# A change to a kernel

A Trainium2 kernel in raw Bass. Each change is traced through the code before it is run; then its result is given, and at the end why.

## The inputs

From the reference program:

~~~python
kernel_name = 'mk_rec_standalone_d1_rec_r8_8d88cc'
_drawn_inputs = setup_inputs
def setup_inputs(seed: int=0):
    np.random.seed(seed)
    _w = jnp.asarray
    def _rec_inputs():
        import jax
        import jax.numpy as jnp
        _rk = jax.random.key(seed)
        r_x = -0.000125008 + 0.999885 * jax.random.normal(jax.random.fold_in(_rk, 1), (2048, 32, 64), jnp.float32)
        return r_x
    r_x = _rec_inputs()
    def _L0_rec_setup():
        import jax, jax.numpy as jnp
        import numpy as np
        B, N_FEAT, D = (2048, 32, 64)
        HID1, HID2, HOF = (1024, 512, 64)
        OUT = 1
        N_PAIRS = N_FEAT * (N_FEAT - 1) // 2
        EPS = 1e-05
        def _batchnorm(h, g, beta):
            m = jnp.mean(h, axis=0)
            v = jnp.var(h, axis=0)
            return g * (h - m) * jax.lax.rsqrt(v + EPS) + beta
        _IU, _JU = np.triu_indices(N_FEAT, k=1)
        key = jax.random.key(seed)
        ks = jax.random.split(key, 16)
        s = 0.02
        return {'x': jax.random.normal(ks[0], (B, N_FEAT, D), dtype=jnp.float32), 'W1': jax.random.normal(ks[1], (N_FEAT * D, HID1), dtype=jnp.float32) * s, 'b1': jnp.zeros((HID1,), jnp.float32), 'g1': jnp.ones((HID1,), jnp.float32), 'beta1': jnp.zeros((HID1,), jnp.float32), 'W2': jax.random.normal(ks[2], (HID1, HID2), dtype=jnp.float32) * s, 'b2': jnp.zeros((HID2,), jnp.float32), 'g2': jnp.ones((HID2,), jnp.float32), 'beta2': jnp.zeros((HID2,), jnp.float32), 'W3': jax.random.normal(ks[3], (HID2, HOF), dtype=jnp.float32) * s, 'b3': jnp.zeros((HOF,), jnp.float32), 'Wc': jax.random.normal(ks[4], (HOF + N_PAIRS, OUT), dtype=jnp.float32) * s, 'bc': jnp.zeros((OUT,), jnp.float32)}
    _L0_rec_all = _L0_rec_setup()
    _L0_rec_in = {k: v for k, v in _L0_rec_all.items() if k in ('W1', 'b1', 'g1', 'beta1', 'W2', 'b2', 'g2', 'beta2', 'W3', 'b3', 'Wc', 'bc')}
    del _L0_rec_all
    return {'r_x': r_x, 'L0_rec_W1': _L0_rec_in['W1'], 'L0_rec_b1': _L0_rec_in['b1'], 'L0_rec_g1': _L0_rec_in['g1'], 'L0_rec_beta1': _L0_rec_in['beta1'], 'L0_rec_W2': _L0_rec_in['W2'], 'L0_rec_b2': _L0_rec_in['b2'], 'L0_rec_g2': _L0_rec_in['g2'], 'L0_rec_beta2': _L0_rec_in['beta2'], 'L0_rec_W3': _L0_rec_in['W3'], 'L0_rec_b3': _L0_rec_in['b3'], 'L0_rec_Wc': _L0_rec_in['Wc'], 'L0_rec_bc': _L0_rec_in['bc']}
def setup_inputs(seed=0):
    import zlib
    import numpy as np
    out = dict(_drawn_inputs(seed))
    spreads = {'L0_rec_b1': (0.0, 2.0),
     'L0_rec_g1': (1.0, 0.6),
     'L0_rec_beta1': (0.0, 2.0),
     'L0_rec_b2': (0.0, 2.0),
     'L0_rec_g2': (1.0, 0.6),
     'L0_rec_beta2': (0.0, 0.8),
     'L0_rec_b3': (0.0, 2.0)}
    factors = {'L0_rec_W1': 2.777, 'L0_rec_W2': 2.77, 'L0_rec_W3': 2.716}
    for name, (base, spread) in spreads.items():
        noise = np.random.default_rng([zlib.crc32(name.encode()), seed]).standard_normal(out[name].shape)
        drawn = base * np.exp(spread * noise) if base else spread * noise
        out[name] = jnp.asarray(drawn.astype(out[name].dtype))
    for name, factor in factors.items():
        out[name] = (out[name] * factor).astype(out[name].dtype)
    return out
~~~

## The kernel

This version passes the check below.

~~~python
import concourse.bass as bass
from concourse import mybir
from contextlib import ExitStack
FP32 = mybir.dt.float32
FP32R = mybir.dt.float32r
ALU = mybir.AluOpType
ACT = mybir.ActivationFunctionType
AX = mybir.AxisListType
P = 128
B, NF, D = 2048, 32, 64
F = NF * D
H1, H2, HO = 1024, 512, 64
EPS = 1e-5
NT = 512
TILES = B // NT
KT = F // P
DK = P // NF
HALF = H1 // 2
MT = HALF // P
K2 = H1 // P
M2 = H2 // P
XT_SLOTS = 8
HL_SLOTS = 4
W_STAGE = 4
BLKS = NT // 32
COLS = B // P
LAG = 5
def build(nc, x, W1, b1, g1, beta1, W2, b2, g2, beta2, W3, b3, Wc, bc, out):
    ctx = ExitStack()
    with ctx:
        def sb(name, shape, dt=FP32):
            return ctx.enter_context(nc.sbuf_tensor(name, shape, dt))
        def sem(name):
            return ctx.enter_context(nc.semaphore(name))
        w_hl = sb("w_hl", [P, KT, 2, HALF], FP32R)
        x_hl = sb("x_hl", [P, HL_SLOTS, 2, NT], FP32R)
        xT = sb("xT", [P, XT_SLOTS, NT])
        x_raw = sb("x_raw", [P, BLKS, NT])
        h1 = sb("h1", [P, K2, TILES, NT])
        w_raw = sb("w_raw", [P, W_STAGE, HALF])
        h2 = x_raw[:, :, :].rearrange("p (m n) c -> p m n c", m=M2)
        pair_sum = h1[:, K2 - 1, :, :]
        pair_prod = h1[:, K2 - 2, :, :]
        ident = sb("ident", [P, P])
        ones = sb("ones", [P, P])
        c_raw = sb("c_raw", [P, NF])
        c_mask = sb("c_mask", [P, DK])
        c_full = sb("c_full", [P, NF, DK])
        c_hl = sb("c_hl", [P, 2, P], FP32R)
        NPAR = 3 * K2 + 3 * M2
        par_rows = sb("par_rows", [NPAR, P])
        par = sb("par", [P, NPAR])
        b1_c, g1_c, be1_c = (par[:, i * K2:(i + 1) * K2] for i in range(3))
        b2_c, g2_c, be2_c = (par[:, 3 * K2 + i * M2:3 * K2 + (i + 1) * M2] for i in range(3))
        w3 = sb("w3", [P, M2, HO])
        w3p = sb("w3p", [P, HO])
        wc_b = sb("wc_b", [P, HO])
        b3_b = sb("b3_b", [P, HO])
        bc_b = sb("bc_b", [P, 1])
        w3c = sb("w3c", [P, M2])
        k3 = sb("k3", [P, 1])
        kc = sb("kc", [P, 1])
        st1 = sb("st1", [P, K2, TILES, 6])
        st2 = sb("st2", [P, M2, TILES, 6])
        mv1 = sb("mv1", [P, K2, 2])
        mv2 = sb("mv2", [P, M2, 2])
        ve = sb("ve", [P, K2])
        sd = sb("sd", [P, K2])
        r0 = sb("r0", [P, K2])
        nt = sb("nt", [P, K2])
        a1 = sb("a1", [P, K2])
        c1 = sb("c1", [P, K2])
        b2f = sb("b2f", [P, M2])
        a2 = sb("a2", [P, M2])
        v2 = sb("v2", [P, M2])
        s2 = sb("s2", [P, M2])
        s2s = sb("s2s", [P, 1])
        y_pair = sb("y_pair", [P, COLS])
        y_sb = sb("y_sb", [P, COLS])
        ps = [ctx.enter_context(nc.psum_tensor(f"ps{i}", [P, NT], FP32)) for i in range(8)]
        ps_y, ps_m = ps[6], ps[7]
        ps_par = ps_m[:, 0:NPAR]
        ps_b2 = ps_m[:, 64:64 + M2]
        ps_k = ps_m[:, 96:97]
        x_loaded = sem("x_loaded")
        w_loaded = [sem(f"w_loaded{i}") for i in range(W_STAGE)]
        w2b_loaded = sem("w2b_loaded")
        c_loaded = sem("c_loaded")
        par_loaded = sem("par_loaded")
        l3_loaded = sem("l3_loaded")
        y_stored = sem("y_stored")
        pool_set = sem("pool_set")
        par_turned = sem("par_turned")
        par_ready = sem("par_ready")
        c_split = sem("c_split")
        c_built = sem("c_built")
        turned = sem("turned")
        x_hi = sem("x_hi")
        x_lo = sem("x_lo")
        w_hi = sem("w_hi")
        w_lo = sem("w_lo")
        pe_steps = sem("pe_steps")
        m_done = sem("m_done")
        prod_done = sem("prod_done")
        sum_done = sem("sum_done")
        h1_ready = sem("h1_ready")
        st1_done = sem("st1_done")
        yp_done = sem("yp_done")
        yp_saved = sem("yp_saved")
        ve_ready = sem("ve_ready")
        sd_ready = sem("sd_ready")
        a1_ready = sem("a1_ready")
        w2_hi = sem("w2_hi")
        w2_lo = sem("w2_lo")
        h_hi = sem("h_hi")
        h_lo = sem("h_lo")
        pe_steps2 = sem("pe_steps2")
        b2_done = sem("b2_done")
        b2_ready = sem("b2_ready")
        m2_done = sem("m2_done")
        h2_ready = sem("h2_ready")
        v2_ready = sem("v2_ready")
        s2_ready = sem("s2_ready")
        y_done = sem("y_done")
        y_ready = sem("y_ready")
        dve_chain = sem("dve_chain")
        x_v = x.rearrange("(g j c) i d -> c g j (i d)", g=4, j=32)
        w1_v = W1.rearrange("(i t e) n -> t i e n", t=KT, e=DK)
        steps = TILES * KT
        VE = [K2 // 2, K2 // 2, M2 - 1, 1]
        block = ctx.enter_context(nc.Block())
        @block.sync
        def _(sp):
            def load_x(n):
                for q in range(4):
                    for cc in range(4):
                        src = x_v[n * 4 + cc, :, :, q * NT:(q + 1) * NT].rearrange("g j f -> j g f")
                        sp.dma_start(x_raw[32 * q:32 * q + 32, 4 * cc:4 * cc + 4, :], src).then_inc(x_loaded, 16)
            def load_w1(s, k):
                if s or k >= W_STAGE:
                    sp.wait_ge(w_hi, s * KT + k - W_STAGE + 1)
                    sp.wait_ge(w_lo, s * KT + k - W_STAGE + 1)
                sp.dma_start(w_raw[:, k % W_STAGE, :],
                             w1_v[k, :, :, s * HALF:(s + 1) * HALF]).then_inc(w_loaded[k % W_STAGE], 16)
            for s in range(2):
                if s:
                    sp.wait_ge(turned, steps)
                load_x(0)
                for k in range(KT):
                    load_w1(s, k)
                with sp.Fori(1, TILES) as n:
                    sp.wait_ge(turned, n * KT + s * steps)
                    load_x(n)
            for k in range(K2 // 2):
                sp.wait_ge(w_hi, KT + KT - W_STAGE + k + 1)
                sp.wait_ge(w_lo, KT + KT - W_STAGE + k + 1)
                sp.dma_start(w_raw[:, k, :], W2[k * P:(k + 1) * P, :]).then_inc(w_loaded[k], 16)
            sp.wait_ge(x_hi, 2 * steps)
            sp.wait_ge(x_lo, 2 * steps)
            sp.dma_start(xT[:, 0:K2 // 2, :],
                         W2[H1 // 2:H1, :].rearrange("(k p) n -> p k n", p=P)).then_inc(w2b_loaded, 16)
            sp.wait_ge(y_ready, 1)
            sp.dma_start(out.rearrange("(p c) o -> p (c o)", c=COLS), y_sb[:, :]).then_inc(y_stored, 16)
            sp.wait_ge(y_stored, 16)
        @block.gpsimd
        def _(pool):
            pool.memset(c_raw[:, :], 0.0).then_inc(pool_set, 1)
            pool.memset(ident[:, :], 0.0).then_inc(pool_set, 1)
            pool.memset(ones[:, :], 1.0).then_inc(pool_set, 1)
            pool.wait_ge(pool_set, 3)
            pool.affine_select(out=ident[:, :], in_=ident[:, :], compare_op=ALU.not_equal, fill=1.0, base=0,
                               pattern=[[-1, P]], channel_multiplier=1).then_inc(pool_set, 1)
            for s in range(2):
                for k in range(KT):
                    pool.wait_ge(w_loaded[k % W_STAGE], 16 * (s * KT // W_STAGE + k // W_STAGE + 1))
                    pool.wait_ge(w_hi, s * KT + k + 1)
                    if s:
                        pool.wait_ge(pe_steps, steps - KT + k + 1)
                    pool.tensor_tensor(w_hl[:, k, 1, :], w_raw[:, k % W_STAGE, :],
                                       w_hl[:, k, 0, :].bitcast(FP32), ALU.subtract).then_inc(w_lo, 1)
        @block.scalar
        def _(act):
            act.wait_ge(pool_set, 3)
            for i in range(NF - 1):
                at = HO + i * (2 * NF - i - 1) // 2
                src = Wc[at:at + NF - 1 - i, :].rearrange("a o -> o a").to_broadcast([DK, NF - 1 - i])
                act.dma_start(c_raw[DK * i:DK * i + DK, i + 1:NF], src).then_inc(c_loaded, 16)
            for i, v in enumerate((b1, g1, beta1)):
                act.dma_start(par_rows[i * K2:(i + 1) * K2, :],
                              v.rearrange("(m p) -> m p", p=P)).then_inc(par_loaded, 16)
            for i, v in enumerate((b2, g2, beta2)):
                act.dma_start(par_rows[3 * K2 + i * M2:3 * K2 + (i + 1) * M2, :],
                              v.rearrange("(m p) -> m p", p=P)).then_inc(par_loaded, 16)
            act.dma_start(w3[:, :, :], W3.rearrange("(m p) h -> p m h", p=P)).then_inc(l3_loaded, 16)
            act.dma_start(wc_b[:, :], Wc[0:HO, :].rearrange("a o -> o a").to_broadcast([P, HO])).then_inc(l3_loaded, 16)
            act.dma_start(b3_b[:, :], b3.rearrange("(o a) -> o a", o=1).to_broadcast([P, HO])).then_inc(l3_loaded, 16)
            act.dma_start(bc_b[:, :], bc.rearrange("(o a) -> o a", o=1).to_broadcast([P, 1])).then_inc(l3_loaded, 16)
            act.wait_ge(c_built, 1)
            act.copy(c_hl[:, 0, :], c_full[:, :, :].rearrange("p j e -> p (j e)")).then_inc(c_split, 1)
            def hi_of_w1(s, k):
                act.wait_ge(w_loaded[k % W_STAGE], 16 * (s * KT // W_STAGE + k // W_STAGE + 1))
                if s:
                    act.wait_ge(pe_steps, steps - KT + k + 1)
                act.copy(w_hl[:, k, 0, :], w_raw[:, k % W_STAGE, :]).then_inc(w_hi, 1)
            def hi_of_x(u, k, first):
                act.wait_ge(turned, u * KT + k + 1)
                if not (first and k < HL_SLOTS):
                    act.wait_ge(pe_steps, u * KT + k - HL_SLOTS + 1)
                act.copy(x_hl[:, k % HL_SLOTS, 0, :], xT[:, k % XT_SLOTS, :]).then_inc(x_hi, 1)
            def relu1(s, u, n):
                for m in range(MT):
                    if m < MT - 1:
                        act.wait_ge(m_done, (u - 1) * (MT - 1) + m + 1)
                    else:
                        act.wait_ge(pe_steps, u * KT)
                    act.activation(h1[:, s * MT + m, n, :], ps[m][:, :], ACT.Relu,
                                   bias=b1_c[:, s * MT + m:s * MT + m + 1]).then_inc(h1_ready, 1)
            for s in range(2):
                for k in range(KT):
                    if s and k == HL_SLOTS - 1:
                        relu1(0, TILES, TILES - 1)
                    hi_of_w1(s, k)
                    hi_of_x(s * TILES, k, s == 0)
                with act.Fori(1, TILES) as n:
                    u = n + s * TILES
                    for k in range(KT):
                        if k == HL_SLOTS - 1:
                            if s == 0:
                                act.wait_ge(par_ready, 1)
                            else:
                                act.wait_ge(yp_saved, 1)
                            relu1(s, u, n - 1)
                        hi_of_x(u, k, False)
            def root(n):
                act.wait_ge(ve_ready, n + 1)
                act.activation(sd[:, 0:VE[n]], ve[:, 0:VE[n]], ACT.Sqrt).then_inc(sd_ready, 1)
            def hi_of_w2(k):
                act.wait_ge(a1_ready, 1 + k // (K2 // 2))
                if k < K2 // 2:
                    act.wait_ge(w_loaded[k], 16 * (2 * KT // W_STAGE + 1))
                    act.wait_ge(pe_steps, 2 * steps - KT + K2)
                    src = w_raw[:, k, :]
                else:
                    act.wait_ge(w2b_loaded, 16)
                    src = xT[:, k - K2 // 2, :]
                act.activation(w_hl[:, k, 0, :], src, ACT.Copy, scale=a1[:, k:k + 1]).then_inc(w2_hi, 1)
            def hi_of_h1(n, k, first):
                if first:
                    act.wait_ge(pe_steps, 2 * steps - KT + K2 + k + 1)
                    if k >= K2 // 2:
                        act.wait_ge(h1_ready, 2 * TILES * MT)
                else:
                    act.wait_ge(pe_steps2, (n - 1) * K2 + k + 1)
                act.copy(w_hl[:, K2 + k, 0, :], h1[:, k, n, :]).then_inc(h_hi, 1)
            def relu2(n):
                for m in range(M2):
                    if m < M2 - 1:
                        act.wait_ge(m2_done, n * (M2 - 1) + m + 1)
                    else:
                        act.wait_ge(pe_steps2, (n + 1) * K2)
                    act.activation(h2[:, m, n, :], ps[m][:, :], ACT.Relu, bias=b2f[:, m:m + 1]).then_inc(h2_ready, 1)
            root(0)
            for k in range(K2 // 2):
                hi_of_w2(k)
            for k in range(K2 // 2):
                hi_of_h1(0, k, True)
            relu1(1, 2 * TILES, TILES - 1)
            for k in range(K2 // 2, K2):
                hi_of_h1(0, k, True)
            root(1)
            for k in range(K2 // 2, K2):
                hi_of_w2(k)
            act.wait_ge(b2_ready, 1)
            with act.Fori(1, TILES) as n:
                for k in range(K2):
                    if k == K2 - 1:
                        relu2(n - 1)
                    hi_of_h1(n, k, False)
            for m in range(M2):
                act.wait_ge(m2_done, (TILES - 1) * (M2 - 1) + m + 1)
                act.activation(h2[:, m, TILES - 1, :], ps[m][:, :], ACT.Relu, bias=b2f[:, m:m + 1]).then_inc(h2_ready, 1)
                if m >= M2 - 2:
                    root(m - M2 + 4)
        @block.tensor
        def _(pe):
            pe.wait_ge(pool_set, 4)
            pe.wait_ge(par_loaded, 96)
            pe.transpose(ps_par, par_rows[:, :], ident[0:NPAR, 0:NPAR]).then_inc(par_turned, 1)
            def three(acc, w_hi_ap, w_lo_ap, x_hi_ap, x_lo_ap, start, stop):
                pe.matmul(acc, w_hi_ap, x_hi_ap, start=start, stop=False)
                pe.matmul(acc, w_hi_ap, x_lo_ap, start=False, stop=False)
                return pe.matmul(acc, w_lo_ap, x_hi_ap, start=False, stop=stop)
            def step1(s, u, k, first_in_sweep):
                hi, lo = x_hl[:, k % HL_SLOTS, 0, :], x_hl[:, k % HL_SLOTS, 1, :]
                pe.wait_ge(x_hi, u * KT + k + 1)
                pe.wait_ge(x_lo, u * KT + k + 1)
                if first_in_sweep:
                    pe.wait_ge(w_hi, s * KT + k + 1)
                    pe.wait_ge(w_lo, s * KT + k + 1)
                for m in range(MT):
                    if k == 0 and not (s == 0 and first_in_sweep):
                        pe.wait_ge(h1_ready, (u - 1) * MT + m + 1)
                    cols = slice(m * P, (m + 1) * P)
                    mm = three(ps[m][:, :], w_hl[:, k, 0, cols], w_hl[:, k, 1, cols], hi, lo, k == 0, k == KT - 1)
                    if k == KT - 1 and m < MT - 1:
                        mm.then_inc(m_done, 1)
                if s == 0:
                    if first_in_sweep and k == 0:
                        pe.wait_ge(c_split, 2)
                    if not (first_in_sweep and k < 2):
                        pe.wait_ge(prod_done, u * KT + k - 1)
                    mm = three(ps[4 + k % 2][:, :], c_hl[:, 0, :], c_hl[:, 1, :], hi, lo, True, True)
                mm.then_inc(pe_steps, 1)
            for s in range(2):
                for k in range(KT):
                    step1(s, s * TILES, k, True)
                    if s and k == 7:
                        pe.wait_ge(sum_done, TILES * (KT - 1))
                        for c in range(COLS):
                            mm = pe.matmul(ps_y[:, c:c + 1], pair_sum[:, c // 4, (c % 4) * P:(c % 4 + 1) * P],
                                           ones[:, 0:1], start=True, stop=True)
                        mm.then_inc(yp_done, 1)
                with pe.Fori(1, TILES) as n:
                    for k in range(KT):
                        step1(s, n + s * TILES, k, False)
            def step2(n, k, first, m_from=0, m_to=M2):
                pe.wait_ge(h_hi, n * K2 + k + 1)
                pe.wait_ge(h_lo, n * K2 + k + 1)
                if first:
                    pe.wait_ge(w2_hi, k + 1)
                    pe.wait_ge(w2_lo, k + 1)
                for m in range(m_from, m_to):
                    if k == 0:
                        if first:
                            pe.wait_ge(h1_ready, (2 * TILES - 1) * MT + m + 1)
                        else:
                            pe.wait_ge(h2_ready, (n - 1) * M2 + m + 1)
                    cols = slice(m * P, (m + 1) * P)
                    mm = three(ps[m][:, :], w_hl[:, k, 0, cols], w_hl[:, k, 1, cols],
                               w_hl[:, K2 + k, 0, :], w_hl[:, K2 + k, 1, :], k == 0, k == K2 - 1)
                    if k == K2 - 1 and (m < M2 - 1 or m_from):
                        mm.then_inc(m2_done, 1)
                    elif m == M2 - 1 and not m_from:
                        mm.then_inc(pe_steps2, 1)
            for k in range(K2):
                step2(0, k, True)
                if k == K2 // 2:
                    pe.wait_ge(a1_ready, 2)
                    for m in range(M2):
                        for kk in range(K2):
                            w = w_raw[:, kk, m * P:(m + 1) * P] if kk < K2 // 2 else \
                                xT[:, kk - K2 // 2, m * P:(m + 1) * P]
                            mm = pe.matmul(ps_b2[:, m:m + 1], w, c1[:, kk:kk + 1], start=(kk == 0), stop=(kk == K2 - 1))
                    mm.then_inc(b2_done, 1)
            with pe.Fori(1, TILES - 1) as n:
                for k in range(K2):
                    step2(n, k, False)
            for m in range(M2):
                for k in range(K2):
                    step2(TILES - 1, k, False, m, m + 1)
            pe.wait_ge(yp_saved, 1)
            for m in range(M2):
                pe.wait_ge(v2_ready, 1 if m < M2 - 1 else 2)
                for c in range(COLS):
                    mm = pe.matmul(ps_y[:, c:c + 1], h2[:, m, c // 4, (c % 4) * P:(c % 4 + 1) * P], v2[:, m:m + 1],
                                   start=(m == 0 and c == 0), stop=(m == M2 - 1), skip_group_check=True)
            mm.then_inc(y_done, 1)
            pe.wait_ge(s2_ready, 1)
            pe.matmul(ps_k, ones[:, :], s2s[:, :], start=True, stop=True).then_inc(y_done, 1)
        @block.vector
        def _(dve):
            chain = [0]
            def link(ins):
                chain[0] += 1
                ins.then_inc(dve_chain, 1)
                dve.wait_ge(dve_chain, chain[0])
            dve.wait_ge(pool_set, 4)
            link(dve.tensor_reduce(c_mask[:, :], ident[:, :].rearrange("p (i e) -> p e i", e=DK), AX.X, ALU.max))
            dve.wait_ge(c_loaded, 16 * (NF - 1))
            for e in range(DK):
                last = dve.tensor_scalar(c_full[:, :, e], c_raw[:, :], c_mask[:, e:e + 1], None, ALU.mult)
            last.then_inc(c_built, 1)
            dve.wait_ge(c_split, 1)
            dve.tensor_tensor(c_hl[:, 1, :], c_full[:, :, :].rearrange("p j e -> p (j e)"),
                              c_hl[:, 0, :].bitcast(FP32), ALU.subtract).then_inc(c_split, 1)
            def turn(u, k, first):
                if k == 0:
                    dve.wait_ge(x_loaded, (u + 1) * 256)
                if not (first and k < XT_SLOTS):
                    dve.wait_ge(x_hi, u * KT + k - XT_SLOTS + 1)
                dve.transpose(xT[:, k % XT_SLOTS, :],
                              x_raw[:, :, :].rearrange("p b (i d) -> p b i d", d=D)[:, :, :, DK * k:DK * k + DK]
                              ).then_inc(turned, 1)
            def lo_of_x(u, k, first):
                dve.wait_ge(x_hi, u * KT + k + 1)
                if not (first and k < HL_SLOTS):
                    dve.wait_ge(pe_steps, u * KT + k - HL_SLOTS + 1)
                dve.tensor_tensor(x_hl[:, k % HL_SLOTS, 1, :], xT[:, k % XT_SLOTS, :],
                                  x_hl[:, k % HL_SLOTS, 0, :].bitcast(FP32), ALU.subtract).then_inc(x_lo, 1)
            def product(n, k):
                dve.wait_ge(pe_steps, n * KT + k + 1)
                dst = pair_sum[:, n, :] if k == 0 else pair_prod[:, k % 4, :]
                dve.tensor_tensor(dst, ps[4 + k % 2][:, :], xT[:, k % XT_SLOTS, :], ALU.mult).then_inc(prod_done, 1)
            def add_up(n, k):
                dve.wait_ge(prod_done, n * KT + k + 1)
                if k >= 2:
                    dve.wait_ge(sum_done, n * (KT - 1) + k - 1)
                dve.tensor_tensor(pair_sum[:, n, :], pair_sum[:, n, :], pair_prod[:, k % 4, :],
                                  ALU.add).then_inc(sum_done, 1)
            def stats1(s, u, n, m):
                dve.wait_ge(h1_ready, (u - 1) * MT + m + 1)
                dve.bn_stats(st1[:, s * MT + m, n, :], h1[:, s * MT + m, n, :]).then_inc(st1_done, 1)
            def steps_of(s, u, n, first, pairs_before, pairs_now):
                for k in range(KT):
                    turn(u, k, first and s == 0)
                    if k >= 1:
                        lo_of_x(u, k - 1, first and s == 0)
                    elif not (first and s == 0):
                        lo_of_x(u - 1, KT - 1, False)
                    if k < LAG and pairs_before:
                        product(n - 1, KT + k - LAG)
                    if k <= LAG and pairs_before:
                        add_up(n - 1, KT + k - LAG - 1)
                    if k >= LAG and pairs_now:
                        product(n, k - LAG)
                    if k >= LAG + 2 and pairs_now:
                        add_up(n, k - LAG - 1)
                    if not (first and s == 0) and HL_SLOTS + 1 <= k < HL_SLOTS + 1 + MT:
                        if first:
                            stats1(s - 1, u, TILES - 1, k - HL_SLOTS - 1)
                        else:
                            stats1(s, u, n - 1, k - HL_SLOTS - 1)
            def fold_scale(g, be, mv, a, c, lo, hi, batch):
                w = hi - lo
                dve.tensor_scalar(ve[:, 0:w], mv[:, lo:hi, 1], EPS, None, ALU.add).then_inc(ve_ready, 1)
                dve.wait_ge(sd_ready, batch + 1)
                link(dve.reciprocal(r0[:, 0:w], sd[:, 0:w]))
                link(dve.tensor_tensor(nt[:, 0:w], r0[:, 0:w], r0[:, 0:w], ALU.mult))
                link(dve.tensor_tensor(nt[:, 0:w], nt[:, 0:w], ve[:, 0:w], ALU.mult))
                link(dve.tensor_scalar(nt[:, 0:w], nt[:, 0:w], -0.5, 1.5, ALU.mult, ALU.add))
                link(dve.tensor_tensor(nt[:, 0:w], nt[:, 0:w], r0[:, 0:w], ALU.mult))
                link(dve.tensor_tensor(a[:, lo:hi], nt[:, 0:w], g[:, lo:hi], ALU.mult))
                link(dve.tensor_tensor(nt[:, 0:w], mv[:, lo:hi, 0], a[:, lo:hi], ALU.mult))
                return dve.tensor_tensor(c[:, lo:hi], be[:, lo:hi], nt[:, 0:w], ALU.subtract)
            def lo_of_w2(k):
                dve.wait_ge(w2_hi, k + 1)
                src = w_raw[:, k, :] if k < K2 // 2 else xT[:, k - K2 // 2, :]
                dve.scalar_tensor_tensor(w_hl[:, k, 1, :], src, a1[:, k:k + 1], w_hl[:, k, 0, :].bitcast(FP32),
                                         ALU.mult, ALU.subtract).then_inc(w2_lo, 1)
            def lo_of_h1(n, k):
                dve.wait_ge(h_hi, n * K2 + k + 1)
                dve.tensor_tensor(w_hl[:, K2 + k, 1, :], h1[:, k, n, :], w_hl[:, K2 + k, 0, :].bitcast(FP32),
                                  ALU.subtract).then_inc(h_lo, 1)
            for s in range(2):
                steps_of(s, s * TILES, TILES if s else 0, True, s == 1, s == 0)
                if s == 0:
                    dve.wait_ge(par_turned, 1)
                    dve.tensor_copy(par[:, :], ps_par).then_inc(par_ready, 1)
                    dve.wait_ge(l3_loaded, 64)
                    for m in range(M2):
                        link(dve.tensor_tensor(w3p[:, :], w3[:, m, :], wc_b[:, :], ALU.mult))
                        link(dve.tensor_reduce(w3c[:, m:m + 1], w3p[:, :], AX.X, ALU.add))
                    link(dve.tensor_tensor(w3p[:, :], b3_b[:, :], wc_b[:, :], ALU.mult))
                    link(dve.tensor_reduce(k3[:, :], w3p[:, :], AX.X, ALU.add))
                    link(dve.tensor_tensor(k3[:, :], k3[:, :], bc_b[:, :], ALU.add))
                else:
                    dve.wait_ge(yp_done, 1)
                    dve.tensor_copy(y_pair[:, :], ps_y[:, 0:COLS]).then_inc(yp_saved, 1)
                with dve.Fori(1, TILES) as n:
                    steps_of(s, n + s * TILES, n, False, s == 0, s == 0)
            lo_of_x(2 * TILES - 1, KT - 1, False)
            dve.wait_ge(st1_done, TILES * MT)
            for m in range(MT):
                link(dve.bn_aggr(mv1[:, m, :], st1[:, m, :, :].rearrange("p t s -> p (t s)")))
            fold_scale(g1_c, be1_c, mv1, a1, c1, 0, MT, 0).then_inc(a1_ready, 1)
            for k in range(K2 // 2):
                lo_of_w2(k)
            for k in range(K2 // 2):
                lo_of_h1(0, k)
            for m in range(MT):
                stats1(1, 2 * TILES, TILES - 1, m)
            dve.wait_ge(st1_done, 2 * TILES * MT)
            for m in range(MT, K2):
                link(dve.bn_aggr(mv1[:, m, :], st1[:, m, :, :].rearrange("p t s -> p (t s)")))
            fold_scale(g1_c, be1_c, mv1, a1, c1, MT, K2, 1).then_inc(a1_ready, 1)
            for k in range(K2 // 2, K2):
                lo_of_w2(k)
                lo_of_h1(0, k)
            dve.wait_ge(b2_done, 1)
            dve.tensor_tensor(b2f[:, :], ps_b2, b2_c, ALU.add).then_inc(b2_ready, 1)
            def stats2(n, m):
                dve.wait_ge(h2_ready, n * M2 + m + 1)
                return dve.bn_stats(st2[:, m, n, :], h2[:, m, n, :])
            with dve.Fori(1, TILES) as n:
                for k in range(K2 - 1):
                    lo_of_h1(n, k)
                for m in range(M2):
                    stats2(n - 1, m)
                lo_of_h1(n, K2 - 1)
            def norm2(lo, hi, batch):
                for m in range(lo, hi):
                    link(stats2(TILES - 1, m))
                    link(dve.bn_aggr(mv2[:, m, :], st2[:, m, :, :].rearrange("p t s -> p (t s)")))
                link(fold_scale(g2_c, be2_c, mv2, a2, s2, lo, hi, batch))
                dve.tensor_tensor(v2[:, lo:hi], a2[:, lo:hi], w3c[:, lo:hi], ALU.mult).then_inc(v2_ready, 1)
                link(dve.tensor_tensor(s2[:, lo:hi], s2[:, lo:hi], w3c[:, lo:hi], ALU.mult))
            norm2(0, M2 - 1, 2)
            norm2(M2 - 1, M2, 3)
            dve.tensor_reduce(s2s[:, :], s2[:, :], AX.X, ALU.add).then_inc(s2_ready, 1)
            dve.wait_ge(y_done, 2)
            link(dve.tensor_tensor(kc[:, :], k3[:, :], ps_k, ALU.add))
            dve.scalar_tensor_tensor(y_sb[:, :], ps_y[:, 0:COLS], kc[:, 0:1], y_pair[:, :], ALU.add,
                                     ALU.add).then_inc(y_ready, 1)
_INS = ['r_x', 'L0_rec_W1', 'L0_rec_b1', 'L0_rec_g1', 'L0_rec_beta1', 'L0_rec_W2', 'L0_rec_b2', 'L0_rec_g2',
        'L0_rec_beta2', 'L0_rec_W3', 'L0_rec_b3', 'L0_rec_Wc', 'L0_rec_bc']
_OUTS = [((B, 1), 'float32')]
def kernel(**inputs):
    import numpy as _np
    import concourse.bacc as _bacc
    from concourse import mybir as _mybir
    from concourse.bass_utils import run_bass_kernel_spmd as _run
    nc = _bacc.Bacc("TRN2", target_bir_lowering=False, num_devices=1)
    arrays, args = {}, []
    for name in _INS:
        a = _np.ascontiguousarray(inputs[name])
        arrays[f"in_{name}_dram"] = a
        args.append(nc.dram_tensor(f"in_{name}_dram", a.shape, _mybir.dt.from_np(a.dtype), kind="ExternalInput").ap())
    for i, (shape, dtype) in enumerate(_OUTS):
        dt = _mybir.dt.from_np(_np.dtype(dtype))
        args.append(nc.dram_tensor(f"out_{i}_dram", shape, dt, kind="ExternalOutput").ap())
    build(nc, *args)
    r = _run(nc, [arrays], core_ids=[0])
    got = tuple(r.results[0][f"out_{i}_dram"] for i in range(len(_OUTS)))
    return got[0]
~~~

## The check

Each version is built for the chip and then run in the instruction-level simulator with its race detector on. The run must end, and the outputs must be finite and agree with the reference within bounds. A version can fail by a data race, a semaphore race, a deadlock, NaN or inf, wrong values, a read of memory that it has not written, or a refusal by the build. The simulator fills memory that was never written with NaN and refuses most reads of bytes that still belong to an earlier tile.

## Change 1, to the kernel above

~~~diff
--- before.py
+++ after.py
@@ -24,7 +24,8 @@
 W_STAGE = 4
 BLKS = NT // 32
 COLS = B // P
-LAG = 5
+LAG = HL_SLOTS
+TURNED_EARLY = KT // 2
 def build(nc, x, W1, b1, g1, beta1, W2, b2, g2, beta2, W3, b3, Wc, bc, out):
     ctx = ExitStack()
     with ctx:
@@ -38,8 +39,8 @@
         x_raw = sb("x_raw", [P, BLKS, NT])
         h1 = sb("h1", [P, K2, TILES, NT])
         w_raw = sb("w_raw", [P, W_STAGE, HALF])
-        h2 = x_raw[:, :, :].rearrange("p (m n) c -> p m n c", m=M2)
-        pair_sum = h1[:, K2 - 1, :, :]
+        h2 = x_raw[:, :, :].rearrange("p (m t) (q n j) -> p m (t q) n j", m=M2, n=TILES, j=32)
+        pair_sum = h1[:, K2 - 1, :, :].rearrange("p t (q n j) -> p (t q) n j", n=TILES, j=32)
         pair_prod = h1[:, K2 - 2, :, :]
         ident = sb("ident", [P, P])
         ones = sb("ones", [P, P])
@@ -124,18 +125,26 @@
         y_done = sem("y_done")
         y_ready = sem("y_ready")
         dve_chain = sem("dve_chain")
-        x_v = x.rearrange("(g j c) i d -> c g j (i d)", g=4, j=32)
+        x_v = x.rearrange("(n j g) i d -> n j g (i d)", n=TILES, j=32)
         w1_v = W1.rearrange("(i t e) n -> t i e n", t=KT, e=DK)
         steps = TILES * KT
         VE = [K2 // 2, K2 // 2, M2 - 1, 1]
+        def turned_slot(s, k):
+            if s == 0 and k >= XT_SLOTS:
+                return h1[:, MT + (k - XT_SLOTS) // TILES, (k - XT_SLOTS) % TILES, :]
+            return xT[:, k % XT_SLOTS, :]
+        def load_x(eng, n, quarters):
+            for q in quarters:
+                eng.dma_start(x_raw[32 * q:32 * q + 32, :, :],
+                              x_v[n, :, :, q * NT:(q + 1) * NT]).then_inc(x_loaded, 16)
+        def reload_x(eng, u, n, quarters):
+            eng.wait_ge(turned, u * KT)
+            load_x(eng, n, quarters)
+        def by_rows(tile):
+            return tile.rearrange("p (g j) -> p g j", j=32)
         block = ctx.enter_context(nc.Block())
         @block.sync
         def _(sp):
-            def load_x(n):
-                for q in range(4):
-                    for cc in range(4):
-                        src = x_v[n * 4 + cc, :, :, q * NT:(q + 1) * NT].rearrange("g j f -> j g f")
-                        sp.dma_start(x_raw[32 * q:32 * q + 32, 4 * cc:4 * cc + 4, :], src).then_inc(x_loaded, 16)
             def load_w1(s, k):
                 if s or k >= W_STAGE:
                     sp.wait_ge(w_hi, s * KT + k - W_STAGE + 1)
@@ -143,14 +152,16 @@
                 sp.dma_start(w_raw[:, k % W_STAGE, :],
                              w1_v[k, :, :, s * HALF:(s + 1) * HALF]).then_inc(w_loaded[k % W_STAGE], 16)
             for s in range(2):
-                if s:
-                    sp.wait_ge(turned, steps)
-                load_x(0)
+                if s == 0:
+                    load_x(sp, 0, (0, 1))
                 for k in range(KT):
                     load_w1(s, k)
-                with sp.Fori(1, TILES) as n:
-                    sp.wait_ge(turned, n * KT + s * steps)
-                    load_x(n)
+                    if k == TURNED_EARLY + W_STAGE:
+                        reload_x(sp, s * TILES + 1, 1, (0, 1))
+                with sp.Fori(2, TILES) as n:
+                    reload_x(sp, n + s * TILES, n, (0, 1))
+                if s == 0:
+                    reload_x(sp, TILES, 0, (0, 1))
             for k in range(K2 // 2):
                 sp.wait_ge(w_hi, KT + KT - W_STAGE + k + 1)
                 sp.wait_ge(w_lo, KT + KT - W_STAGE + k + 1)
@@ -180,7 +191,8 @@
                                        w_hl[:, k, 0, :].bitcast(FP32), ALU.subtract).then_inc(w_lo, 1)
         @block.scalar
         def _(act):
-            act.wait_ge(pool_set, 3)
+            load_x(act, 0, (2, 3))
+            act.wait_ge(pool_set, 1)
             for i in range(NF - 1):
                 at = HO + i * (2 * NF - i - 1) // 2
                 src = Wc[at:at + NF - 1 - i, :].rearrange("a o -> o a").to_broadcast([DK, NF - 1 - i])
@@ -195,18 +207,18 @@
             act.dma_start(wc_b[:, :], Wc[0:HO, :].rearrange("a o -> o a").to_broadcast([P, HO])).then_inc(l3_loaded, 16)
             act.dma_start(b3_b[:, :], b3.rearrange("(o a) -> o a", o=1).to_broadcast([P, HO])).then_inc(l3_loaded, 16)
             act.dma_start(bc_b[:, :], bc.rearrange("(o a) -> o a", o=1).to_broadcast([P, 1])).then_inc(l3_loaded, 16)
-            act.wait_ge(c_built, 1)
-            act.copy(c_hl[:, 0, :], c_full[:, :, :].rearrange("p j e -> p (j e)")).then_inc(c_split, 1)
             def hi_of_w1(s, k):
                 act.wait_ge(w_loaded[k % W_STAGE], 16 * (s * KT // W_STAGE + k // W_STAGE + 1))
                 if s:
                     act.wait_ge(pe_steps, steps - KT + k + 1)
                 act.copy(w_hl[:, k, 0, :], w_raw[:, k % W_STAGE, :]).then_inc(w_hi, 1)
-            def hi_of_x(u, k, first):
+            def hi_of_x(s, u, k, n_next, first=False):
                 act.wait_ge(turned, u * KT + k + 1)
                 if not (first and k < HL_SLOTS):
                     act.wait_ge(pe_steps, u * KT + k - HL_SLOTS + 1)
-                act.copy(x_hl[:, k % HL_SLOTS, 0, :], xT[:, k % XT_SLOTS, :]).then_inc(x_hi, 1)
+                act.copy(x_hl[:, k % HL_SLOTS, 0, :], turned_slot(s, k)).then_inc(x_hi, 1)
+                if k == TURNED_EARLY + 1 and n_next is not None:
+                    reload_x(act, u + 1, n_next, (2, 3))
             def relu1(s, u, n):
                 for m in range(MT):
                     if m < MT - 1:
@@ -215,22 +227,27 @@
                         act.wait_ge(pe_steps, u * KT)
                     act.activation(h1[:, s * MT + m, n, :], ps[m][:, :], ACT.Relu,
                                    bias=b1_c[:, s * MT + m:s * MT + m + 1]).then_inc(h1_ready, 1)
+            def tile1(s, u, n, n_next):
+                for k in range(KT):
+                    if k == HL_SLOTS - 1:
+                        relu1(s, u, n - 1)
+                    hi_of_x(s, u, k, n_next)
             for s in range(2):
                 for k in range(KT):
                     if s and k == HL_SLOTS - 1:
                         relu1(0, TILES, TILES - 1)
                     hi_of_w1(s, k)
-                    hi_of_x(s * TILES, k, s == 0)
-                with act.Fori(1, TILES) as n:
-                    u = n + s * TILES
-                    for k in range(KT):
-                        if k == HL_SLOTS - 1:
-                            if s == 0:
-                                act.wait_ge(par_ready, 1)
-                            else:
-                                act.wait_ge(yp_saved, 1)
-                            relu1(s, u, n - 1)
-                        hi_of_x(u, k, False)
+                    hi_of_x(s, s * TILES, k, 1, first=(s == 0))
+                    if s == 0 and k == 0:
+                        act.wait_ge(c_built, 1)
+                        act.copy(c_hl[:, 0, :], c_full[:, :, :].rearrange("p j e -> p (j e)")).then_inc(c_split, 1)
+                if s == 0:
+                    act.wait_ge(par_ready, 1)
+                else:
+                    act.wait_ge(yp_saved, 1)
+                with act.Fori(1, TILES - 1) as n:
+                    tile1(s, n + s * TILES, n, n + 1)
+                tile1(s, (s + 1) * TILES - 1, TILES - 1, None if s else 0)
             def root(n):
                 act.wait_ge(ve_ready, n + 1)
                 act.activation(sd[:, 0:VE[n]], ve[:, 0:VE[n]], ACT.Sqrt).then_inc(sd_ready, 1)
@@ -258,7 +275,7 @@
                         act.wait_ge(m2_done, n * (M2 - 1) + m + 1)
                     else:
                         act.wait_ge(pe_steps2, (n + 1) * K2)
-                    act.activation(h2[:, m, n, :], ps[m][:, :], ACT.Relu, bias=b2f[:, m:m + 1]).then_inc(h2_ready, 1)
+                    act.activation(h2[:, m, :, n, :], by_rows(ps[m][:, :]), ACT.Relu, bias=b2f[:, m:m + 1]).then_inc(h2_ready, 1)
             root(0)
             for k in range(K2 // 2):
                 hi_of_w2(k)
@@ -278,7 +295,7 @@
                     hi_of_h1(n, k, False)
             for m in range(M2):
                 act.wait_ge(m2_done, (TILES - 1) * (M2 - 1) + m + 1)
-                act.activation(h2[:, m, TILES - 1, :], ps[m][:, :], ACT.Relu, bias=b2f[:, m:m + 1]).then_inc(h2_ready, 1)
+                act.activation(h2[:, m, :, TILES - 1, :], by_rows(ps[m][:, :]), ACT.Relu, bias=b2f[:, m:m + 1]).then_inc(h2_ready, 1)
                 if m >= M2 - 2:
                     root(m - M2 + 4)
         @block.tensor
@@ -317,7 +334,7 @@
                     if s and k == 7:
                         pe.wait_ge(sum_done, TILES * (KT - 1))
                         for c in range(COLS):
-                            mm = pe.matmul(ps_y[:, c:c + 1], pair_sum[:, c // 4, (c % 4) * P:(c % 4 + 1) * P],
+                            mm = pe.matmul(ps_y[:, c:c + 1], pair_sum[:, c, :, :].rearrange("p n j -> p (n j)"),
                                            ones[:, 0:1], start=True, stop=True)
                         mm.then_inc(yp_done, 1)
                 with pe.Fori(1, TILES) as n:
@@ -362,7 +379,7 @@
             for m in range(M2):
                 pe.wait_ge(v2_ready, 1 if m < M2 - 1 else 2)
                 for c in range(COLS):
-                    mm = pe.matmul(ps_y[:, c:c + 1], h2[:, m, c // 4, (c % 4) * P:(c % 4 + 1) * P], v2[:, m:m + 1],
+                    mm = pe.matmul(ps_y[:, c:c + 1], h2[:, m, c, :, :].rearrange("p n j -> p (n j)"), v2[:, m:m + 1],
                                    start=(m == 0 and c == 0), stop=(m == M2 - 1), skip_group_check=True)
             mm.then_inc(y_done, 1)
             pe.wait_ge(s2_ready, 1)
@@ -374,62 +391,71 @@
                 chain[0] += 1
                 ins.then_inc(dve_chain, 1)
                 dve.wait_ge(dve_chain, chain[0])
-            dve.wait_ge(pool_set, 4)
-            link(dve.tensor_reduce(c_mask[:, :], ident[:, :].rearrange("p (i e) -> p e i", e=DK), AX.X, ALU.max))
-            dve.wait_ge(c_loaded, 16 * (NF - 1))
-            for e in range(DK):
-                last = dve.tensor_scalar(c_full[:, :, e], c_raw[:, :], c_mask[:, e:e + 1], None, ALU.mult)
-            last.then_inc(c_built, 1)
-            dve.wait_ge(c_split, 1)
-            dve.tensor_tensor(c_hl[:, 1, :], c_full[:, :, :].rearrange("p j e -> p (j e)"),
-                              c_hl[:, 0, :].bitcast(FP32), ALU.subtract).then_inc(c_split, 1)
-            def turn(u, k, first):
+            def build_c():
+                dve.wait_ge(pool_set, 4)
+                link(dve.tensor_reduce(c_mask[:, :], ident[:, :].rearrange("p (i e) -> p e i", e=DK), AX.X, ALU.max))
+                dve.wait_ge(c_loaded, 16 * (NF - 1))
+                for e in range(DK):
+                    last = dve.tensor_scalar(c_full[:, :, e], c_raw[:, :], c_mask[:, e:e + 1], None, ALU.mult)
+                last.then_inc(c_built, 1)
+                dve.wait_ge(c_split, 1)
+                dve.tensor_tensor(c_hl[:, 1, :], c_full[:, :, :].rearrange("p j e -> p (j e)"),
+                                  c_hl[:, 0, :].bitcast(FP32), ALU.subtract).then_inc(c_split, 1)
+            def turn(s, u, k, first=False, after_a=False):
+                if s == 1 and k >= XT_SLOTS:
+                    dve.wait_ge(x_lo, u * KT + k - XT_SLOTS + 1)
+                elif not first:
+                    dve.wait_ge(x_lo, (u - 1) * KT + (k + XT_SLOTS if s == 1 and not after_a else k) + 1)
+                    if s == 0 or after_a:
+                        dve.wait_ge(prod_done, (u - 1) * KT + k + 1)
                 if k == 0:
-                    dve.wait_ge(x_loaded, (u + 1) * 256)
-                if not (first and k < XT_SLOTS):
-                    dve.wait_ge(x_hi, u * KT + k - XT_SLOTS + 1)
-                dve.transpose(xT[:, k % XT_SLOTS, :],
+                    dve.wait_ge(x_loaded, (u + 1) * 64)
+                dve.transpose(turned_slot(s, k),
                               x_raw[:, :, :].rearrange("p b (i d) -> p b i d", d=D)[:, :, :, DK * k:DK * k + DK]
                               ).then_inc(turned, 1)
-            def lo_of_x(u, k, first):
+            def lo_of_x(s, u, k, first=False):
                 dve.wait_ge(x_hi, u * KT + k + 1)
                 if not (first and k < HL_SLOTS):
                     dve.wait_ge(pe_steps, u * KT + k - HL_SLOTS + 1)
-                dve.tensor_tensor(x_hl[:, k % HL_SLOTS, 1, :], xT[:, k % XT_SLOTS, :],
+                dve.tensor_tensor(x_hl[:, k % HL_SLOTS, 1, :], turned_slot(s, k),
                                   x_hl[:, k % HL_SLOTS, 0, :].bitcast(FP32), ALU.subtract).then_inc(x_lo, 1)
             def product(n, k):
                 dve.wait_ge(pe_steps, n * KT + k + 1)
-                dst = pair_sum[:, n, :] if k == 0 else pair_prod[:, k % 4, :]
-                dve.tensor_tensor(dst, ps[4 + k % 2][:, :], xT[:, k % XT_SLOTS, :], ALU.mult).then_inc(prod_done, 1)
+                dst = pair_sum[:, :, n, :] if k == 0 else by_rows(pair_prod[:, k % 4, :])
+                dve.tensor_tensor(dst, by_rows(ps[4 + k % 2][:, :]), by_rows(turned_slot(0, k)),
+                                  ALU.mult).then_inc(prod_done, 1)
             def add_up(n, k):
                 dve.wait_ge(prod_done, n * KT + k + 1)
                 if k >= 2:
                     dve.wait_ge(sum_done, n * (KT - 1) + k - 1)
-                dve.tensor_tensor(pair_sum[:, n, :], pair_sum[:, n, :], pair_prod[:, k % 4, :],
+                dve.tensor_tensor(pair_sum[:, :, n, :], pair_sum[:, :, n, :], by_rows(pair_prod[:, k % 4, :]),
                                   ALU.add).then_inc(sum_done, 1)
             def stats1(s, u, n, m):
                 dve.wait_ge(h1_ready, (u - 1) * MT + m + 1)
                 dve.bn_stats(st1[:, s * MT + m, n, :], h1[:, s * MT + m, n, :]).then_inc(st1_done, 1)
-            def steps_of(s, u, n, first, pairs_before, pairs_now):
+            def steps_of(s, u, n, first=False, last=False):
                 for k in range(KT):
-                    turn(u, k, first and s == 0)
-                    if k >= 1:
-                        lo_of_x(u, k - 1, first and s == 0)
-                    elif not (first and s == 0):
-                        lo_of_x(u - 1, KT - 1, False)
-                    if k < LAG and pairs_before:
+                    if k < LAG and (s == 0 and not first or s == 1 and first):
                         product(n - 1, KT + k - LAG)
-                    if k <= LAG and pairs_before:
+                    elif k >= LAG and s == 0:
+                        product(n, k - LAG)
+                    lo_of_x(s, u, k, first and s == 0)
+                    for kk in (2 * k + 1, 2 * k + 2):
+                        if kk < KT:
+                            turn(s, u, kk, first and s == 0, first and s == 1)
+                    if k == KT - 1 and not last:
+                        turn(s, u + 1, 0)
+                    if k <= LAG and (s == 0 and not first or s == 1 and first):
                         add_up(n - 1, KT + k - LAG - 1)
-                    if k >= LAG and pairs_now:
-                        product(n, k - LAG)
-                    if k >= LAG + 2 and pairs_now:
+                    elif k >= LAG + 2 and s == 0:
                         add_up(n, k - LAG - 1)
-                    if not (first and s == 0) and HL_SLOTS + 1 <= k < HL_SLOTS + 1 + MT:
-                        if first:
-                            stats1(s - 1, u, TILES - 1, k - HL_SLOTS - 1)
-                        else:
-                            stats1(s, u, n - 1, k - HL_SLOTS - 1)
+                    if HL_SLOTS <= k < HL_SLOTS + MT:
+                        if not first:
+                            stats1(s, u, n - 1, k - HL_SLOTS)
+                        elif s:
+                            stats1(s - 1, u, TILES - 1, k - HL_SLOTS)
+                    if first and s == 0 and k == 0:
+                        build_c()
             def fold_scale(g, be, mv, a, c, lo, hi, batch):
                 w = hi - lo
                 dve.tensor_scalar(ve[:, 0:w], mv[:, lo:hi, 1], EPS, None, ALU.add).then_inc(ve_ready, 1)
@@ -452,7 +478,9 @@
                 dve.tensor_tensor(w_hl[:, K2 + k, 1, :], h1[:, k, n, :], w_hl[:, K2 + k, 0, :].bitcast(FP32),
                                   ALU.subtract).then_inc(h_lo, 1)
             for s in range(2):
-                steps_of(s, s * TILES, TILES if s else 0, True, s == 1, s == 0)
+                if s == 0:
+                    turn(0, 0, 0, first=True)
+                steps_of(s, s * TILES, s * TILES, first=True)
                 if s == 0:
                     dve.wait_ge(par_turned, 1)
                     dve.tensor_copy(par[:, :], ps_par).then_inc(par_ready, 1)
@@ -466,9 +494,9 @@
                 else:
                     dve.wait_ge(yp_done, 1)
                     dve.tensor_copy(y_pair[:, :], ps_y[:, 0:COLS]).then_inc(yp_saved, 1)
-                with dve.Fori(1, TILES) as n:
-                    steps_of(s, n + s * TILES, n, False, s == 0, s == 0)
-            lo_of_x(2 * TILES - 1, KT - 1, False)
+                with dve.Fori(1, TILES - s) as n:
+                    steps_of(s, n + s * TILES, n)
+            steps_of(1, 2 * TILES - 1, TILES - 1, last=True)
             dve.wait_ge(st1_done, TILES * MT)
             for m in range(MT):
                 link(dve.bn_aggr(mv1[:, m, :], st1[:, m, :, :].rearrange("p t s -> p (t s)")))
@@ -490,7 +518,7 @@
             dve.tensor_tensor(b2f[:, :], ps_b2, b2_c, ALU.add).then_inc(b2_ready, 1)
             def stats2(n, m):
                 dve.wait_ge(h2_ready, n * M2 + m + 1)
-                return dve.bn_stats(st2[:, m, n, :], h2[:, m, n, :])
+                return dve.bn_stats(st2[:, m, n, :], h2[:, m, :, n, :])
             with dve.Fori(1, TILES) as n:
                 for k in range(K2 - 1):
                     lo_of_h1(n, k)
~~~

### Trace

1. The diff, in order:
- Constants: `LAG` goes from 5 to 4; `TURNED_EARLY` is 8.
- Views: `h2` becomes [P,4,16,4,32] over `x_raw`; `pair_sum` becomes [P,16,4,32] over `h1[7]`.
- `x_v` splits rows as (n j g). `turned_slot` puts pass-0 steps 8..15 in `h1[4]` and `h1[5]`. `load_x`/`reload_x` serve both sync and scalar.
- sync: quarters 0 and 1 only, with one reload inside the weight loop.
- scalar: quarters 2 and 3, `pool_set` wait 3 to 1, later `c_hl` copy, `tile1`, hoisted `par_ready`/`yp_saved` waits, strided `h2` writes.
- tensor: new lhsT views.
- vector: `build_c` moved, `turn` two steps per iteration, new waits, strided product/add/stats, last tile peeled.

2. Views and meaning. Row = n*512 + j*16 + g. A load covers [32 j, 16 g, 512] on both sides. The 32x32 turn yields column g*32+j. `by_rows` gives [P,16,32], and `pair_sum[:, :, n, :]` has the same shape. Strides are 128 for (t q), since t is 512 = 4*128, then 32 for n and 1 for j, so the merges are legal. `pair_sum[:, c, :, :]` flattens to 128 contiguous columns p = n*32+j, giving output row p*16+c. `out.rearrange("(p c) o -> p (c o)")` has exactly that layout. The `h2` view matches.

3. Does `x_loaded` count one thing? Four DMAs of 16 make 64 per tile, and `turn` waits `(u + 1) * 64`. A reload for tile v waits `turned >= 16v`, which includes turn(v-1,0), itself behind `x_loaded >= 64v`. No later tile's increments can therefore fill an earlier count, even with two issuing queues. Sync loads tiles 0; 1; 2,3; 4; then 5; 6,7. Scalar loads 0, then next tiles 1, 2, 3, 4, 5, 6, 7, with None at the last. The sets agree, and the DRAM tile is n = u mod 4 (tile 4 uses 0, tile 5 uses 1).

4. Do the reloads overwrite unread `x_raw`? `turned >= 16v` means all 16 turns of tile v-1 have completed. The early turn(v,0) comes only after the new load. Closed.

5. Pass-0 slots. turn(u,kk) overwrites tile u-1's kk and waits `x_lo >= 16(u-1)+kk+1` and the same count of `prod_done`. `lo_of_x` waits `x_hi`, so scalar's read is covered too. Can the vector queue wait on its own later work? At iteration 3, kk is 7,8; at 4, 9,10; at 7, 15. product(n-1,12..15) is issued at iterations 0..3, before kk=12 at iteration 5. No self-deadlock.

6. Change of pass. Tile 3's last iteration calls turn(0,4,0): slot `xT[0]` in either pass, waits x_lo 49 and prod_done 49, both issued. In tile 4, kk=1..7 use `after_a` and need prod_done up to 56; product(3,11), count 60, was issued in tile 3. kk=8..15 reuse xT slots of tile 4's own kk-8 and wait x_lo 64+kk-7: kk=8 at iteration 3 needs 65, kk=15 at iteration 7 needs 72, just issued by `lo_of_x(7)`. Later tiles need `16(u-1)+kk+9` for kk<8, at most the full previous tile. Closed.

7. Do pass-1 `h1[4..7]` writes hit living slots? `relu1(1, 5, 0)` sits after `act.wait_ge(yp_saved, 1)`. That save follows the whole of tile 4's vector work, including product(3,15) at iteration 3, and PE's sum read behind `sum_done >= 60`. During pass 0 `relu1` writes only `h1[0..3]`. No overlap.

8. Counts with LAG 4. In a middle tile, iterations 0..3 give products 12..15 of n-1, and 4..15 give 0..11 of n. Adds: iterations 0..4 give 11..15, and 6..15 give 1..10, so 15 per tile and 60 in all. product(k) reuses ring slot k%4 at iteration k+4; add_up(k-4) ran at k+1, and add_up(k-2) had waited for add_up(k-3). `prod_done` orders each add after its product.

9. Cross-engine cycle at a tile start, u=1. PE step 15 of tile 0 waits prod_done 14, which is product(0,13), issued at vector iteration 1 and needing pe_steps 14. It is free. relu1 at scalar k=3 needs pe_steps 16; hi_of_x(0..2) precede it with pe_steps 13..15. Vector iteration 3 runs product(0,15) at pe_steps 16, then `lo_of_x(3)` follows hi_of_x(3). PE step (1,0) needs h1_ready 1..4 and prod_done 15. stats1 at iteration 4 follows relu1. No cycle.

10. Scalar blocks at k=9 on `turned >= 16(u+1)`. Vector iteration 7 supplies it, needing x_hi 16u+8 and pe_steps 16u+4, both already possible. Sync blocks after weight 12 on the same count, which needs no weight beyond 12. In pass 1 weights wait behind the tile-4 reload at turned 64, reached at tile 3's iteration 7.

11. Start. Does moving `build_c` deadlock? Vector: turn 0, lo_of_x(0) on x_hi 1, turns 1 and 2, then `c_built`. Scalar copies after hi_of_x(0); vector subtracts after c_split 1. PE waits c_split 2 before its c matmul and blocks neither. PE's own main matmuls come first. `pool_set >= 1` covers the first memset, `c_raw`; each Q7 core serves Pool instructions in FIFO order and completion needs all eight, so the first increment belongs to it. PE and vector still wait for 4.

12. Hoisted `par_ready`: vector sends it after tile 0, whose last turn(1,0) needs x_loaded 128, issued by scalar at k=9 and sync at weight 12. `yp_saved`: tile 4's last turn needs x_loaded 384, issued likewise. Both precede the waits.

13. Tail. Vector pass 1 runs tile 4, then n=1,2, then tile 7 with `last=True`: x_lo reaches 128, which releases the W2 load into `xT[0:4]`. stats1 gives 12 for tiles 1..3 plus 4 in tile 4, then 12 plus the four explicit ones.

14. Operands. Product reads one PSUM tensor and one SBUF tensor. `relu2` writes SBUF with matching [P,16,32]. `bn_stats` now takes [P,16,32] strided instead of [P,512], still 512 elements into six values. The Trainium skill does not say how this instruction treats several free dims; access patterns of this rank are ordinary for vector operands. This point stays slightly open.

15. Weighing. No fault was found in slot reuse, counts or row order. The riskiest new access is the parking of turned tiles in `h1[4]`/`h1[5]`, closed by `prod_done` in `turn` and by `act.wait_ge(yp_saved, 1)`. The remaining doubt is the multi-dimensional `bn_stats` input. The forecast is a pass.

Verdict before the run: it passes the check (chance of passing: 80 in 100).

### Result

The version passed the check.

## Why change 1 passed

A near version deadlocked:

~~~text
DeadlockException: Deadlock detected!
simulate(): machine quiescent with 19 timeline(s) still parked — deadlock:
  core 0 I-1212: parked on SemWait { wait: SyncWait { sync_type: semaphore, id: 116, ant_name: Some("x_hi"), wait_mode: sem_ge_imm, wait_value: Some(1), wait_reg: None }, receive_overhead_ns: 12 }
  core 0 I-225: parked on SemWait { wait: SyncWait { sync_type: semaphore, id: 118, ant_name: Some("w_hi"), wait_mode: sem_ge_imm, wait_value: Some(2), wait_reg: None }, receive_overhead_ns: 35 }
[cut]
~~~

From that version to this one:

~~~diff
--- before.py
+++ after.py
@@ -238,8 +238,8 @@
                         relu1(0, TILES, TILES - 1)
                     hi_of_w1(s, k)
+                    hi_of_x(s, s * TILES, k, 1, first=(s == 0))
                     if s == 0 and k == 0:
                         act.wait_ge(c_built, 1)
                         act.copy(c_hl[:, 0, :], c_full[:, :, :].rearrange("p j e -> p (j e)")).then_inc(c_split, 1)
-                    hi_of_x(s, s * TILES, k, 1, first=(s == 0))
                 if s == 0:
                     act.wait_ge(par_ready, 1)
@@ -402,5 +402,11 @@
                 dve.tensor_tensor(c_hl[:, 1, :], c_full[:, :, :].rearrange("p j e -> p (j e)"),
                                   c_hl[:, 0, :].bitcast(FP32), ALU.subtract).then_inc(c_split, 1)
-            def turn(s, u, k):
+            def turn(s, u, k, first=False, after_a=False):
+                if s == 1 and k >= XT_SLOTS:
+                    dve.wait_ge(x_lo, u * KT + k - XT_SLOTS + 1)
+                elif not first:
+                    dve.wait_ge(x_lo, (u - 1) * KT + (k + XT_SLOTS if s == 1 and not after_a else k) + 1)
+                    if s == 0 or after_a:
+                        dve.wait_ge(prod_done, (u - 1) * KT + k + 1)
                 if k == 0:
                     dve.wait_ge(x_loaded, (u + 1) * 64)
@@ -437,5 +443,5 @@
                     for kk in (2 * k + 1, 2 * k + 2):
                         if kk < KT:
-                            turn(s, u, kk)
+                            turn(s, u, kk, first and s == 0, first and s == 1)
                     if k == KT - 1 and not last:
                         turn(s, u + 1, 0)
@@ -474,5 +480,5 @@
             for s in range(2):
                 if s == 0:
-                    turn(0, 0, 0)
+                    turn(0, 0, 0, first=True)
                 steps_of(s, s * TILES, s * TILES, first=True)
                 if s == 0:
~~~

The easiest place to break is the start, where `build_c` now runs inside vector iteration 0, behind `lo_of_x(s, u, k, first and s == 0)`. That call waits for `x_hi` 1. `c_built` follows only from `build_c`, so scalar must issue `hi_of_x(s, s * TILES, k, 1, first=(s == 0))` before `act.wait_ge(c_built, 1)`. This version does. Vector can then take `x_hi` 1, turn steps 1 and 2, raise `c_built`, and finish the lo half after scalar's `c_split`.

The near version had the same scalar call after the `c_built` wait. Scalar waited for vector, and vector waited in `lo_of_x` for scalar. The message fits. I-1212 is parked on `x_hi` 1: vector's first `lo_of_x` and PE's first `step1` both wait for that value. I-225 is parked on `w_hi` 2, which gpsimd's step 1 and sync's `load_w1(0, 5)` both wait for: scalar had raised `w_hi` once and never reached `hi_of_w1(0, 1)`. The rule comes from the code: each queue meets its waits in program order, so neither queue can reach the increment that the other needs.

The waits that the other hunks add in `turn` protect slot reuse. They cannot cure this cycle. What their absence would do is not run, because the near version stopped first.

On a chip. No chip run of this version is shown, and a pass in the simulator leaves that open.

The trace in hindsight. The forecast was right. Step 11 decided it: "Scalar copies after hi_of_x(0)" is the order whose reversal deadlocks. Step 15 ranked the parked slots in `h1` first instead.

Step 8 is false at k=3: "add_up(k-2) had waited for add_up(k-3)". add_up(n,1) has no `sum_done` wait (`if k >= 2`), and slot 3 was last read by add_up(n-1,15). The run reported no race there. The sentence also fails at k=2, where no add_up(n,0) exists; there add_up(n-1,15) had waited for add_up(n-1,14), the last reader of slot 2.

The waits and load counts of steps 3, 5, 6, 9, 10, 12 and 13 recount correctly. The pass settles, for build and simulator, step 14's doubt about `bn_stats` reading a strided [P,16,32] input.

To carry over. When setup work moves into the first iteration of a pipelined loop, list the waits ahead of it on its queue and check that the engine which waits for its result has already issued every increment of its own that those waits need.
